# A change to a kernel

A Trainium2 kernel in raw Bass. Each change is traced through the code before it is run; then its result is given, and at the end why.

## The inputs

From the reference program:

~~~python
kernel_name = 'mk_vit_tower_d1_tok_img768_r4_ecd18a'
~~~

The reference program's inputs, by name, type and shape:

~~~text
x: float32 [2, 32, 128, 128]
L0_tok_conv_w: float32 [128, 32, 8, 8]
L0_tok_conv_b: float32 [128]
L0_tok_ln1_g: float32 [2, 128]
L0_tok_ln1_b: float32 [2, 128]
L0_tok_qkv_w: float32 [2, 128, 1536]
L0_tok_out_w: float32 [2, 512, 128]
L0_tok_out_b: float32 [2, 128]
L0_tok_ln2_g: float32 [2, 128]
L0_tok_ln2_b: float32 [2, 128]
L0_tok_ff1_w: float32 [2, 128, 512]
L0_tok_ff1_b: float32 [2, 512]
L0_tok_ff2_w: float32 [2, 512, 128]
L0_tok_ff2_b: float32 [2, 128]
L0_tok_lnf_g: float32 [128]
L0_tok_lnf_b: float32 [128]
L0_tok_head_w: float32 [128, 192]
L0_tok_head_b: float32 [192]
L0_attn_W_qkv: float32 [192, 576]
L0_attn_W_out: float32 [192, 192]
L0_attn_b_out: float32 [192]
L0_ffn_w_fc: float32 [768, 192]
L0_ffn_b_fc: float32 [768]
L0_ffn_w_proj: float32 [192, 768]
L0_ffn_b_proj: float32 [192]
L0_ffn_alpha_e: float32 [3]
L0_ffn_alpha_r: float32 [3]
~~~

## The kernel

This version passes the check below. Parts that the changes do not touch are left out, as marked.

~~~python
from contextlib import ExitStack
import numpy as np
import concourse.bass as bass
from concourse import mybir
F32 = mybir.dt.float32
F32R = mybir.dt.float32r
ALU = mybir.AluOpType
ACT = mybir.ActivationFunctionType
AX_X = mybir.AxisListType.X
P = 128
IMAGES, LAYERS = 2, 2
CHANNELS, SIDE, PATCH = 32, 128, 8
TOKENS = (SIDE // PATCH) ** 2
TILES = TOKENS // P
D = 128
KCONV = CHANNELS * PATCH * PATCH // P
HEADS, DH = 8, 64
INNER = HEADS * DH
PAIRS = INNER // P
FF = 512
FC = FF // P
E = 192
EC = 96
ECH = E // EC
EA, EB = 128, 64
HG = 6
KVW = EC + HG
H3, D3 = 12, 16
HMAX = 768
HC = HMAX // P
# ... lines 31 to 33 left out
HSEG, ESEG = HMAX // SEG, E // SEG
EPS_LN, EPS_Z = 1e-5, 1e-6
STEPS = IMAGES * LAYERS
COL = {}
# ... lines 38 to 49 left out
def build(nc, small, convb, norm_rows0, norm_rows1, ff_norm_rows0, ff_norm_rows1, embed0, patches1, qkv_w, rest_w, rows, mix, fc_w, proj_w,
          head_w, aqkv_w, aout_w, out):
    with ExitStack() as ctx:
        def sb(name, shape, dt=F32):
            return ctx.enter_context(nc.sbuf_tensor(name, shape, dt))
        def sem(name):
            return ctx.enter_context(nc.semaphore(name))
        def per_image(name, shape, dt=F32):
            return [sb(f"{name}{i}", shape, dt) for i in range(IMAGES)]
# ... lines 59 to 63 left out
        def col(name, n=0):
            at = P + KVW + COL[name][0] + n
# ... lines 66 to 74 left out
        aqkvw = sb("aqkvw", [P, ECH, 3 * E])
        fcw = sb("fcw", [P, ECH, HMAX])
        aqkvw_parts = parts("aqkvw", [P, ECH, 3 * E])
        fcw_parts = parts("fcw", [P, ECH, HMAX])
# ... lines 79 to 86 left out
        aoutw = sb("aoutw", [EC, ECH, E])
# ... lines 88 to 90 left out
        alpha_mask_e = sb("alpha_mask_e", [MIX, E + EB])
# ... lines 92 to 94 left out
        fcb = sb("fcb", [P, HC])
# ... lines 96 to 101 left out
        def ff2w(l, c):
            at = PAIRS * D + FF + c * D
            return restw[l][:, at:at + D]
        def bias_row(name, n=0, width=D):
            at = ROW[name] + n * width
            return rows_sb[:, at:at + width]
        x = per_image("x", [P, TILES, D])
        xb = per_image("xb", [P, TILES, D])
        h = per_image("h", [P, TILES, E])
        hb = per_image("hb", [P, TILES, E])
        stats = per_image("stats", [P, TILES, 9])
        stats3 = per_image("stats3", [P, TILES, 9])
        mv = per_image("mv", [P, TILES, 2])
        rstd = per_image("rstd", [P, TILES])
        xg = per_image("xg", [P, TILES, D])
        y = per_image("y", [P, TILES, D])
# ... lines 118 to 124 stand in the diff
        nqmax = per_image("nqmax", [P, TILES, HEADS])
        qsum = per_image("qsum", [P, TILES, HEADS])
        rqsum = per_image("rqsum", [P, TILES, HEADS])
# ... lines 128 to 146 left out
        hid3 = [patches1_sb[:, HC * i:HC * (i + 1), :] for i in range(IMAGES)]
        v3 = per_image("v3", [P, TILES, ECH, KVW])
        kv3 = per_image("kv3", [EC, ECH, KVW])
        den3 = per_image("den3", [P, TILES, H3])
        z3 = per_image("z3", [P, TILES, H3])
        qT3 = [patches1_sb[0:EC, IMAGES * HC + ECH * i:IMAGES * HC + ECH * (i + 1), :] for i in range(IMAGES)]
        attT3 = [qkvw[0][0:EC, i * ECH * TOKENS:(i + 1) * ECH * TOKENS].rearrange("p (c t) -> p c t", c=ECH)
# ... lines 154 to 157 left out
        bank = [ctx.enter_context(nc.psum_tensor(f"bank{i}", [P, 512], F32)) for i in range(8)]
        HROW_BANK = bank[6]
        CONV_BANK = [(bank[1], bank[5]), (bank[3], bank[6])]
        MIX_BANK = [bank[7], bank[0]]
        TURN1_BANK = [bank[4], bank[2], bank[3], bank[2]]
        TURN2_BANK = [bank[2], bank[6], bank[7], bank[4]]
        Q_BANK = [(bank[7], bank[1]), (bank[4], bank[3]), (bank[5], bank[1]), (bank[6], bank[2])]
        K_BANK = [(bank[5], bank[4]), (bank[6], bank[1]), (bank[3], bank[0]), (bank[3], bank[5])]
        KT_BANK = [(bank[2], bank[1]), (bank[0], bank[6]), (bank[4], bank[7]), (bank[5], bank[1])]
        QT_BANK = [(bank[5], bank[7]), (bank[0], bank[5]), (bank[3], bank[0]), (bank[7], bank[0])]
        ATT_BANK = [(bank[4], bank[3]), (bank[3], bank[7]), (bank[2], bank[2]), (bank[5], bank[2])]
        FF1_BANK = [(bank[4], bank[1]), (bank[7], bank[5]), (bank[4], bank[3]), (bank[5], bank[3])]
        FF2_BANK = [(bank[3], bank[0]), (bank[6], bank[4]), (bank[0], bank[7]), (bank[5], bank[4])]
        YK_BANK = [bank[4], bank[1], bank[4], bank[4]]
        VOUT_BANK = [(bank[2], bank[7]), (bank[2], bank[1])]
        CW_BANK = [bank[2], bank[6], bank[7], bank[3]]
        TURNF_BANK = [bank[6], bank[4]]
# ... lines 175 to 191 stand in the diff
            "rg", "rows", "small", "v0")}
        aqkv_weight_high, attention3_columns, attention3_ready, attention3_turned, attention_done, centred1 = (
            sem(n) for n in ("aqkv_weight_high", "attention3_columns", "attention3_ready", "attention3_turned", "attention_done", "centred1",))
        centred3, centred_last, coefficients_ready, context3_done, context3_ready, value_out_done = (
            sem(n) for n in ("centred3", "centred_last", "coefficients_ready", "context3_done", "context3_ready", "value_out_done",))
        value_out_ready_act, value_out_ready_dve, context_out_done, context_scaled_ready, conv_done, denominator3_ready = (
            sem(n) for n in ("value_out_ready_act", "value_out_ready_dve", "context_out_done", "context_scaled_ready", "conv_done", "denominator3_ready",))
        deviation1_ready, deviation2_ready, deviation3_ready, deviation4_ready, deviation_last_ready, fc3_done = (
            sem(n) for n in ("deviation1_ready", "deviation2_ready", "deviation3_ready", "deviation4_ready", "deviation_last_ready", "fc3_done",))
        ff1_done, ff1_weight_low, ff2_done, ff_in_high, ff_in_low, fc_mixed = (
            sem(n) for n in ("ff1_done", "ff1_weight_low", "ff2_done", "ff_in_high", "ff_in_low", "fc_mixed",))
        gelu3_ready, gelu_ready, h_and_proj_bias, h_mid, h_ready, head_done = (
            sem(n) for n in ("gelu3_ready", "gelu_ready", "h_and_proj_bias", "h_mid", "h_ready", "head_done",))
        head_in_ready, high3, high4, inverse3_ready, k_done, k_exp_ready = (
            sem(n) for n in ("head_in_ready", "high3", "high4", "inverse3_ready", "k_done", "k_exp_ready",))
        k_inverse_ready, k_max_ready, k_tokens_act, k_tokens_dve, k_turned, key_weight_high = (
            sem(n) for n in ("k_inverse_ready", "k_max_ready", "k_tokens_act", "k_tokens_dve", "k_turned", "key_weight_high",))
        key_weight_low0, keys_of_y_done, keys_of_y_ready_act, keys_of_y_ready_dve, last_turned, low3 = (
            sem(n) for n in ("key_weight_low0", "keys_of_y_done", "keys_of_y_ready_act", "keys_of_y_ready_dve", "last_turned", "low3",))
        low4, mean1_ready, mean2_ready, mean3_ready, mean4_ready, mean_last_ready = (
            sem(n) for n in ("low4", "mean1_ready", "mean2_ready", "mean3_ready", "mean4_ready", "mean_last_ready",))
        moments1_done, moments2_done, moments3_done, moments4_done, moments_done, moments_last_done = (
            sem(n) for n in ("moments1_done", "moments2_done", "moments3_done", "moments4_done", "moments_done", "moments_last_done",))
        normalised2, normalised4, numerators3_done, out3_done, out_ready, phi3_exp_ready = (
            sem(n) for n in ("normalised2", "normalised4", "numerators3_done", "out3_done", "out_ready", "phi3_exp_ready",))
        phi3_plus_one_ready, phi3_ready, proj3_done, proj_masks_ready, q3_columns, q3_turned = (
            sem(n) for n in ("phi3_plus_one_ready", "phi3_ready", "proj3_done", "proj_masks_ready", "q3_columns", "q3_turned",))
        q_columns_act, q_done, q_exp_ready, q_inverse_ready, q_max_ready, q_normalised = (
            sem(n) for n in ("q_columns_act", "q_done", "q_exp_ready", "q_inverse_ready", "q_max_ready", "q_normalised",))
        q_shifted, q_sum_ready, q_turned, qk3_done, query_weight_high, rest_high3 = (
            sem(n) for n in ("q_shifted", "q_sum_ready", "q_turned", "qk3_done", "query_weight_high", "rest_high3",))
        rest_high4, turned3, turned4, v3_done, v3_ready, x_and_ff2_bias = (
            sem(n) for n in ("rest_high4", "turned3", "turned4", "v3_done", "v3_ready", "x_and_ff2_bias",))
        x_mid, x_new, x_ready, xn_turned, y_high, y_low = (
            sem(n) for n in ("x_mid", "x_new", "x_ready", "xn_turned", "y_high", "y_low",))
        centred2, fc_weight_high, ff1_weight_high = sem("centred2"), sem("fc_weight_high"), sem("ff1_weight_high")
# ... lines 228 to 233 stand in the diff
        @block.sync
        def _(sp):
            def load(dst, src, name):
                sp.dma_start(dst, src).then_inc(loaded[name], 16)
# ... lines 238 to 255 left out
            load(aqkvw[:], aqkv_w, "aqkv")
            load_patches(8, 16, "patches1b")
            load(norm_rows_sb[1][:], norm_rows1.to_broadcast([P, GROW]), "rows")
            load(rows_sb[:], rows.to_broadcast([P, NROW]), "rows")
# ... lines 260 to 264 left out
            load(fcw[:], fc_w, "fc")
# ... lines 266 to 269 left out
            sp.wait_ge(out_ready, 2)
            store(0, 1)
            store(0, 0)
            sp.wait_ge(out_ready, 3)
            store(1, 0)
            sp.wait_ge(out_ready, 4)
# ... lines 276 to 278 left out
        def _(pe):
            def warm_up(dst, n):
                for _ in range(n):
                    mm = nc.tensor.matmul(dst[:, 0:E], ones[:, 0:P], ones[:], start=True, stop=True)
                return mm
            def conv(i, first, last):
                for c in range(first, last):
                    for t in range(TILES):
                        left = (embed_sb[:, c, D + t * P:D + (t + 1) * P] if i == 0
                                else patches1_sb[:, c, t * P:(t + 1) * P])
                        mm = nc.tensor.matmul(CONV_BANK[i][t][:, 0:D], left, embed_sb[:, c, 0:D],
# ... lines 290 to 293 left out
            def turn(dst, src):
                for t in range(TILES):
                    mm = nc.tensor.transpose(dst[:, t * P:(t + 1) * P], src[:, t, 0:D], ident)
                return mm
            def turn3(dst, dst_rest, src):
                for t in range(TILES):
                    nc.tensor.transpose(dst[:, t * P:(t + 1) * P], src[:, t, 0:EA], ident)
                    mm = nc.tensor.transpose(dst_rest[0:EB, t * P:(t + 1) * P], src[:, t, EA:E], ident)
                return mm
            def q_high(s, t):
                l, i = divmod(s, IMAGES)
                for part in range(2):
                    mm = nc.tensor.matmul(Q_BANK[s][t][:], yT_hi[i][:, t * P:(t + 1) * P],
# ... lines 307 to 312 left out
            def k_high(s, c):
                l, i = divmod(s, IMAGES)
                for part in range(2):
                    mm = nc.tensor.matmul(K_BANK[s][c // 2][:, (c % 2) * TOKENS:(c % 2 + 1) * TOKENS],
# ... lines 317 to 324 left out
            def turn_k(s, t, half):
                for c in (2 * half, 2 * half + 1):
                    mm = nc.tensor.transpose(KT_BANK[s][t][:, c * P:(c + 1) * P], kexp[:, c, t * P:(t + 1) * P], ident)
                return mm
            def turn_q(s, t):
                for c in range(PAIRS):
                    mm = nc.tensor.transpose(QT_BANK[s][t][:, c * P:(c + 1) * P], qn[:, t, c * P:(c + 1) * P], ident)
# ... lines 332 to 335 left out
            def value_out(l):
                for p in range(PAIRS):
                    for odd in range(2):
                        rows = slice(odd * DH, (odd + 1) * DH)
                        at = 2 * INNER + p * P
                        mm = nc.tensor.matmul(VOUT_BANK[l][odd][:, p * D:(p + 1) * D], qkvw[l][rows, at:at + P],
                                              outw(l, p)[rows, :], start=True, stop=True)
                return mm
            def context_out(s, half):
                for p in (2 * half, 2 * half + 1):
                    for odd in range(2):
                        n = 2 * p + odd
                        mm = nc.tensor.matmul(CW_BANK[s][odd * DH:(odd + 1) * DH, p * D:(p + 1) * D],
# ... lines 349 to 351 left out
            def attend(s, t, half):
                for c in (2 * half, 2 * half + 1):
                    mm = nc.tensor.matmul(ATT_BANK[s][t][:, 0:D], qT[:, t, c * P:(c + 1) * P], cw[:, c, :],
                                          start=(c == 0), stop=(c == PAIRS - 1))
                return mm
            def ff1_high(s, c):
                l, i = divmod(s, IMAGES)
                for part in range(2):
                    mm = nc.tensor.matmul(FF1_BANK[s][c // 2][:, (c % 2) * TOKENS:(c % 2 + 1) * TOKENS],
                                          ff1w_parts[l][part][:, c * P:(c + 1) * P], yT_hi[i][:],
                                          start=(part == 0), stop=False)
                return mm
# ... lines 364 to 367 left out
            def ff2(s, c):
                for t in range(TILES):
                    mm = nc.tensor.matmul(FF2_BANK[s][t][:, 0:D], hid[:, c, t * P:(t + 1) * P],
                                          ff2w(s // IMAGES, c), start=(c == 0), stop=(c == FC - 1))
                return mm
# ... lines 373 to 377 left out
            def mix_proj_masks():
                for c in range(HC):
                    at = c * (ESEG + 1)
                    mm = nc.tensor.matmul(MIX_BANK[1][:, at:at + ESEG + 1], mask_h[:, c * P:(c + 1) * P],
                                          alpha_eseg[:], start=True, stop=True)
                return mm
            def head_offset():
                return nc.tensor.matmul(HROW_BANK[:, 0:E], lnf_b_wide, headw[:], start=True, stop=True)
# ... lines 386 to 407 stand in the diff
                        mm = nc.tensor.matmul(CTX3_BANK[i][0:EC, c * KVW:(c + 1) * KVW],
                                              qk3[i][:, t, E + c * EC:E + (c + 1) * EC], v3[i][:, t, c, :],
                                              start=(t == 0), stop=(t == TILES - 1))
                return mm
            def turn_heads(dst, src):
                for t in range(TILES):
                    for c in range(ECH):
                        at = c * TOKENS + t * P
                        mm = nc.tensor.transpose(dst[0:EC, at:at + P], src[:, t, c * EC:(c + 1) * EC], ident)
                return mm
            def numerators3(i):
                for t in range(TILES):
                    for c in range(ECH):
                        at = (t * ECH + c) * KVW
                        mm = nc.tensor.matmul(NUM3_BANK[i][:, at:at + KVW], qT3[i][:, c, t * P:(t + 1) * P],
                                              kv3[i][:, c, :], start=True, stop=True)
                return mm
            def attend3(i, t):
                for c in range(ECH):
# ... lines 427 to 440 stand in the diff
            pe.wait_ge(consts_set, 1)
            warm_up(bank[0], 4)
            pe.wait_ge(loaded["embed0"], 16)
            conv(0, 0, 1)
            warm_up(bank[0], 2)
# ... lines 446 to 449 left out
            warm_up(bank[0], 2)
# ... lines 451 to 476 left out
            pe.wait_ge(y_high, 1)
            pe.wait_ge(key_weight_low0, 1)
# ... lines 479 to 485 stand in the diff
            k_high(0, 2)
            k_low(0, 1).then_inc(k_done, 1)
# ... lines 488 to 752 left out
            pe.wait_ge(gelu_ready, 16)
            ff2(3, 3).then_inc(ff2_done, 1)
# ... lines 755 to 762 stand in the diff
            turn(TURNF_BANK[1], xn[1]).then_inc(last_turned, 1)
            qk3_low(0, 1).then_inc(qk3_done, 1)
# ... lines 765 to 772 stand in the diff
            context3(0).then_inc(context3_done, 1)
            pe.wait_ge(centred3, 4)
            pe.wait_ge(q3_columns, 1)
            turn3(TURN3_BANK[1], TURN3_REST_BANK[1], xn[1]).then_inc(turned3, 1)
# ... lines 777 to 786 stand in the diff
            pe.wait_ge(attention3_columns, 1)
# ... lines 788 to 795 stand in the diff
            context3(1).then_inc(context3_done, 1)
            pe.wait_ge(normalised4, 2)
            pe.wait_ge(q3_columns, 2)
# ... lines 799 to 827 stand in the diff
            pe.wait_ge(gelu3_ready, 5)
            proj3(0, 4, 0).then_inc(proj3_done, 1)
            proj3(0, 4, 1).then_inc(proj3_done, 1)
# ... lines 831 to 854 stand in the diff
            proj3(1, 4, 0).then_inc(proj3_done, 1)
            proj3(1, 4, 1).then_inc(proj3_done, 1)
            pe.wait_ge(gelu3_ready, 12)
            proj3(1, 5, 0).then_inc(proj3_done, 1)
            proj3(1, 5, 1).then_inc(proj3_done, 1)
        @block.vector
        def _(dve):
            def moments(i, t, src):
                return nc.vector.bn_stats(stats[i][:, t, 0:6], src)
# ... lines 864 to 875 left out
            def normalise(i, t, src, width):
                return nc.vector.tensor_scalar(xn[i][:, t, 0:width], src[i][:, t, 0:width], mv[i][:, t, 0:1],
                                               rstd[i][:, t:t + 1], ALU.subtract, ALU.mult)
            def centre(i, t, src, width):
                return nc.vector.tensor_scalar(xn[i][:, t, 0:width], src[i][:, t, 0:width], mv[i][:, t, 0:1], None,
# ... lines 881 to 885 left out
            def low_part(lo, exact, hi):
                return nc.vector.tensor_tensor(lo, exact, hi.bitcast(F32), ALU.subtract)
# ... lines 888 to 899 left out
            def qk_low_part(l, half):
                at = slice(half * INNER, (half + 1) * INNER)
# ... lines 902 to 922 left out
            def evict(dst, src):
                return nc.vector.tensor_copy(dst, src)
# ... lines 925 to 948 left out
            def rest_low_part3(i, bankof):
                return low_part(yT3_rest[i][EB:P, :], bankof[0:EB, 0:TOKENS], yT3_rest[i][0:EB, :])
# ... lines 951 to 953 left out
            def context3_view(i):
                return CTX3_BANK[i][0:EC, 0:ECH * KVW].rearrange("p (c e) -> p c e", c=ECH)
            def context3_masked(i):
                return nc.vector.tensor_tensor(kv3[i][:, :, 0:EC], context3_view(i)[:, :, 0:EC],
                                               headmask[:, 0:EC].unsqueeze(1).to_broadcast([EC, ECH, EC]), ALU.mult)
            def context3_sums(i):
                return nc.vector.scalar_tensor_tensor(out=kv3[i][:, :, EC:KVW], in0=context3_view(i)[:, :, EC:KVW],
                                                      scalar=1.0,
                                                      in1=headmask[:, EC:KVW].unsqueeze(1).to_broadcast([EC, ECH, HG]),
# ... lines 963 to 965 left out
            def denominator3(i):
                return nc.vector.tensor_scalar(den3[i][:].rearrange("p t (c h) -> p (t c) h", c=ECH),
                                               num3(i)[:, :, EC:KVW], EPS_Z, None, ALU.add)
            def inverse3(i):
                return nc.vector.reciprocal(z3[i][:], den3[i][:])
            def attention3(i, t):
                return nc.vector.tensor_tensor(
                    att3[i][:, t, :].rearrange("p (c h d) -> p c h d", c=ECH, d=D3),
                    num3(i)[:, ECH * t:ECH * (t + 1), 0:EC].rearrange("p c (h d) -> p c h d", d=D3),
# ... lines 975 to 979 left out
            def add_ff3(i, t):
                return nc.vector.tensor_tensor(outs[i][:, t, :], PROJ3_BANK[i][t][:, 0:E], hb[i][:, t, :], ALU.add)
            nc.vector.memset(ones[:], 1.0).then_inc(consts_set, 1)
            nc.vector.memset(minus_half[:], -0.5).then_inc(consts_set, 1)
            for i in range(IMAGES):
                nc.vector.memset(stats[i][:, :, 6:8], 0.0).then_inc(consts_set, 1)
                nc.vector.memset(stats[i][:, :, 8:9], D * EPS_LN).then_inc(consts_set, 1)
# ... lines 987 to 997 stand in the diff
            moments(0, 1, CONV_BANK[0][1][:, 0:D]).then_inc(moments_done, 1)
# ... lines 999 to 1016 left out
            low_part(yT_lo[0][:], TURN1_BANK[0][:, 0:TOKENS], yT_hi[0][:]).then_inc(y_low, 1)
# ... lines 1018 to 1025 left out
            dve.wait_ge(consts_set, 1)
# ... lines 1027 to 1060 left out
            low_part(yT_lo[1][:], TURN1_BANK[1][:, 0:TOKENS], yT_hi[1][:]).then_inc(y_low, 1)
# ... lines 1062 to 1163 left out
            low_part(yT_lo[0][:], TURN1_BANK[2][:, 0:TOKENS], yT_hi[0][:]).then_inc(y_low, 1)
# ... lines 1165 to 1191 left out
            low_part(yT_lo[1][:], TURN1_BANK[3][:, 0:TOKENS], yT_hi[1][:]).then_inc(y_low, 1)
# ... lines 1193 to 1325 left out
            dve.wait_ge(x_new, 8)
            moments(1, 1, x[1][:, 1, :]).then_inc(moments_last_done, 1)
# ... lines 1328 to 1334 stand in the diff
            mean_and_variance(1, 1, stats).then_inc(mean_last_ready, 1)
            dve.wait_ge(mean_last_ready, 3)
# ... lines 1337 to 1358 left out
            dve.wait_ge(context3_done, 1)
            context3_masked(0).then_inc(context3_ready, 1)
# ... lines 1361 to 1368 stand in the diff
            denominator3(0).then_inc(denominator3_ready, 1)
            dve.wait_ge(denominator3_ready, 1)
# ... lines 1371 to 1393 left out
            context3_masked(1).then_inc(context3_ready, 1)
            context3_sums(1).then_inc(context3_ready, 1)
# ... lines 1396 to 1402 stand in the diff
            denominator3(1).then_inc(denominator3_ready, 1)
            dve.wait_ge(denominator3_ready, 2)
# ... lines 1405 to 1420 left out
            normalise(1, 0, h, E).then_inc(normalised4, 1)
# ... lines 1422 to 1429 stand in the diff
            dve.wait_ge(h_and_proj_bias, 1)
            add_ff3(0, 0).then_inc(out_ready, 1)
            dve.wait_ge(proj3_done, 12)
            add_ff3(0, 1).then_inc(out_ready, 1)
            dve.wait_ge(proj3_done, 23)
            dve.wait_ge(h_and_proj_bias, 2)
            add_ff3(1, 0).then_inc(out_ready, 1)
            dve.wait_ge(proj3_done, 24)
            add_ff3(1, 1).then_inc(out_ready, 1)
        @block.scalar
        def _(act):
            def evict(dst, src):
                return nc.scalar.activation(dst, src, ACT.Copy)
            def gain(i, bankof):
                return nc.scalar.activation(yT[i], bankof[:, 0:TOKENS], ACT.Copy, scale=col("lnf_g"))
            def k_exp(s, c):
                i = s % IMAGES
                return nc.scalar.activation(kexp[:, c, :], K_BANK[s][c // 2][:, (c % 2) * TOKENS:(c % 2 + 1) * TOKENS],
                                            ACT.Exp, bias=nkmax[i][:, c:c + 1], accum_out=ksum[i][:, c:c + 1])
# ... lines 1449 to 1457 left out
            def gelu(s, c):
                return nc.scalar.activation(hid[:, c, :], FF1_BANK[s][c // 2][:, (c % 2) * TOKENS:(c % 2 + 1) * TOKENS],
                                            ACT.Gelu, bias=col("ff1_b", s // IMAGES * FC + c))
# ... lines 1461 to 1466 left out
            def phi3_exp(i, t):
                return nc.scalar.activation(qk3e[i][:, t, :], QK3_BANK[i][t][:, 0:2 * E], ACT.Exp,
                                            scale=rstd[i][:, t:t + 1])
            def phi3_plus_one(i, t):
                return nc.scalar.activation(qk3p[i][:, t, :], QK3_BANK[i][t][:, 0:2 * E], ACT.Identity,
# ... lines 1472 to 1482 stand in the diff
            evict(x[0][:, 1, :], CONV_BANK[0][1][:, 0:D]).then_inc(x_ready, 1)
            act.wait_ge(loaded["qkv0k"], 16)
# ... lines 1485 to 1490 left out
            evict(aqkvw_parts[0][:, 1, :], aqkvw[:, 1, :]).then_inc(aqkv_weight_high, 1)
            act.wait_ge(k_max_ready, 1)
            k_exp(0, 0).then_inc(k_exp_ready, 1)
            evict(aqkvw_parts[0][:, 0, :], aqkvw[:, 0, :]).then_inc(aqkv_weight_high, 1)
# ... lines 1495 to 1607 left out
            evict(fcw_parts[0][:, 0, :], fcw[:, 0, :]).then_inc(fc_weight_high, 1)
            evict(fcw_parts[0][:, 1, :], fcw[:, 1, :]).then_inc(fc_weight_high, 1)
# ... lines 1610 to 1631 left out
            act.wait_ge(ff1_done, 16)
            gelu(3, 2).then_inc(gelu_ready, 1)
# ... lines 1634 to 1639 stand in the diff
            act.wait_ge(last_turned, 2)
            gain(1, TURNF_BANK[1]).then_inc(head_in_ready, 1)
# ... lines 1642 to 1645 left out
            act.wait_ge(v3_done, 2)
            v3_to_sbuf(0, 0).then_inc(v3_ready, 1)
            v3_to_sbuf(0, 1).then_inc(v3_ready, 1)
            act.wait_ge(q3_turned, 1)
# ... lines 1650 to 1655 stand in the diff
            phi3_exp(1, 0).then_inc(phi3_exp_ready, 1)
            act.wait_ge(attention3_turned, 1)
            evict(attT3[0].rearrange("p c t -> p (c t)"), AT3_BANK[0][0:EC, 0:ECH * TOKENS]).then_inc(attention3_columns, 1)
# ... lines 1659 to 1661 left out
            act.wait_ge(v3_done, 4)
            v3_to_sbuf(1, 0).then_inc(v3_ready, 1)
            v3_to_sbuf(1, 1).then_inc(v3_ready, 1)
            act.wait_ge(q3_turned, 2)
# ... lines 1666 to 1671 stand in the diff
            evict(attT3[1].rearrange("p c t -> p (c t)"), AT3_BANK[1][0:EC, 0:ECH * TOKENS]).then_inc(attention3_columns, 1)
            gelu3(0, 1).then_inc(gelu3_ready, 1)
            act.wait_ge(fc3_done, 4)
            gelu3(0, 2).then_inc(gelu3_ready, 1)
            gelu3(0, 3).then_inc(gelu3_ready, 1)
            act.wait_ge(fc3_done, 6)
            gelu3(0, 4).then_inc(gelu3_ready, 1)
# ... lines 1679 to 1684 stand in the diff
            act.wait_ge(fc3_done, 10)
            gelu3(1, 2).then_inc(gelu3_ready, 1)
            gelu3(1, 3).then_inc(gelu3_ready, 1)
            act.wait_ge(fc3_done, 12)
            gelu3(1, 4).then_inc(gelu3_ready, 1)
            gelu3(1, 5).then_inc(gelu3_ready, 1)
        @block.gpsimd
        def _(pool):
            def inverse_deviation(i):
                return nc.gpsimd.tensor_tensor(rstd[i][:], mv[i][:, :, 1], minus_half[:], ALU.pow)
            def low_part(lo, exact, hi):
                return nc.gpsimd.tensor_tensor(lo, exact, hi.bitcast(F32), ALU.subtract)
            def qk_low_part(l, half):
                at = slice(half * INNER, (half + 1) * INNER)
                return low_part(qkw_parts[l][1][:, at], qkvw[l][:, at], qkw_parts[l][0][:, at])
# ... lines 1700 to 1709 left out
            def mix_biases():
                b_fc = small_sb[:, P + KVW + COL["b_fc"][0]:P + KVW + COL["b_fc"][0] + HC]
                nc.gpsimd.tensor_tensor(fcb[:], proj_mix[:, :, ESEG], b_fc, ALU.mult)
                return nc.gpsimd.tensor_tensor(projb[:], projb[:], bias_row("b_proj", 0, E), ALU.mult)
            def mix_fc(c):
                view = fcw[:, c, :].rearrange("p (s n) -> p s n", n=SEG)
                return nc.gpsimd.tensor_tensor(view, view, fc_mix[:, c, :].unsqueeze(2).to_broadcast([P, HSEG, SEG]),
                                               ALU.mult)
            def mix_proj():
                for c in range(HC):
                    view = projw[:, c, :].rearrange("p (s n) -> p s n", n=SEG)
                    last = nc.gpsimd.tensor_tensor(view, view,
# ... lines 1722 to 1732 stand in the diff
            inverse_deviation(1).then_inc(deviation1_ready, 1)
            pool.wait_ge(loaded["rows"], 32)
# ... lines 1735 to 1741 left out
            low_part(aqkvw_parts[1][:, 0, :], aqkvw[:, 0, :], aqkvw_parts[0][:, 0, :])
# ... lines 1743 to 1746 left out
            low_part(ff1w_parts[0][1][:], ff1w(0), ff1w_parts[0][0][:]).then_inc(ff1_weight_low, 1)
# ... lines 1748 to 1772 left out
            low_part(ff1w_parts[1][1][:], ff1w(1), ff1w_parts[1][0][:]).then_inc(ff1_weight_low, 1)
# ... lines 1774 to 1783 left out
            low_part(fcw_parts[1][:, 0, :], fcw[:, 0, :], fcw_parts[0][:, 0, :])
# ... lines 1785 to 1787 left out
            pool.wait_ge(normalised2, 8)
            add_row(1, bias_row("ff2_b", 1)).then_inc(x_and_ff2_bias, 1)
# ... lines 1790 to 1796 stand in the diff
            pool.wait_ge(mean_last_ready, 4)
            inverse_deviation(1).then_inc(deviation_last_ready, 1)
# ... lines 1799 to 1809 left out
def _chunks(w, rows):
    return np.ascontiguousarray(w.reshape(w.shape[0] // rows, rows, w.shape[1]).transpose(1, 0, 2))
def _rows192(w):
    return np.stack([w[0:EA], np.concatenate([w[EA:E], w[EA:E]])], axis=1)
def kernel(**inputs):
# ... lines 1815 to 1817 left out
    T = "L0_tok_"
# ... lines 1819 to 1829 left out
    headmask[:EC, :EC] = np.kron(np.eye(HG, dtype=np.float32), np.ones((D3, D3), np.float32))
# ... lines 1831 to 1836 left out
    rows = np.concatenate([a[T + "out_b"].reshape(-1), a[T + "ff2_b"].reshape(-1), a[T + "head_b"],
                           a["L0_attn_b_out"], a["L0_ffn_b_proj"]])[None]
    rest = [np.concatenate([_chunks(a[T + "out_w"][l], P).reshape(P, -1), a[T + "ff1_w"][l],
# ... lines 1840 to 1863 left out
~~~

## The check

Each version is built for the chip and then run in the instruction-level simulator with its race detector on. The run must end, and the outputs must be finite and agree with the reference within bounds. A version can fail by a data race, a semaphore race, a deadlock, NaN or inf, wrong values, a read of memory that it has not written, or a refusal by the build. The simulator fills memory that was never written with NaN and refuses most reads of bytes that still belong to an earlier tile.

## Change 1, to the kernel above

~~~diff
--- before.py
+++ after.py
@@ -118,7 +118,8 @@
         xn = per_image("xn", [P, TILES, E])
         yT = [y[i][:].rearrange("p t n -> p (t n)") for i in range(IMAGES)]
         yT_hi, yT_lo = (per_image(f"yT_{part}", [P, TOKENS], F32R) for part in ("hi", "lo"))
-        yT3_hi, yT3_lo, yT3_rest = (per_image(f"yT3_{part}", [P, TOKENS], F32R) for part in ("hi", "lo", "rest"))
+        yT3_hi, yT3_lo, yT3_rest, rest3_copy = (
+            per_image(name, [P, TOKENS], F32R) for name in ("yT3_hi", "yT3_lo", "yT3_rest", "rest3_copy"))
         nkmax = per_image("nkmax", [P, PAIRS])
         ksum = per_image("ksum", [P, PAIRS])
         rksum = per_image("rksum", [P, PAIRS])
@@ -175,17 +176,17 @@
         HEAD_BANK = [bank[2], bank[7]]
         TURN3_BANK = [bank[2], bank[0]]
         TURN3_REST_BANK = [bank[7], bank[6]]
-        TURN4_BANK = [bank[3], bank[5]]
-        TURN4_REST_BANK = [bank[4], bank[1]]
-        V3_BANK = [bank[3], bank[0]]
+        TURN4_BANK = [bank[3], bank[1]]
+        TURN4_REST_BANK = [bank[4], bank[7]]
+        V3_BANK = [(bank[3], bank[0]), (bank[0], bank[5])]
         CTX3_BANK = [bank[1], bank[6]]
         Q3_BANK = [bank[6], bank[3]]
         NUM3_BANK = [bank[1], bank[6]]
         AT3_BANK = [bank[5], bank[1]]
         ATT3_BANK = [bank[2], bank[7]]
         QK3_BANK = [(bank[5], bank[1]), (bank[3], bank[7])]
-        PROJ3_BANK = [(bank[0], bank[3]), (bank[4], bank[5])]
-        FC3_BANK = [(bank[3], bank[2], bank[6]), (bank[5], bank[0], bank[0])]
+        PROJ3_BANK = [(bank[0], bank[4]), (bank[1], bank[7])]
+        FC3_BANK = [bank[3], bank[2], bank[6], bank[5], bank[3], bank[2]]
         loaded = {n: sem(f"loaded_{n}") for n in (
             "aout", "aqkv", "cb", "embed0", "embed1", "embed2", "embed3", "embed4", "fc", "head",
             "ff_norm0", "ff_norm1", "mix", "patches1a", "patches1b", "proj", "qkv0k", "qkv0q", "qkv1", "rest0", "rest1",
@@ -228,6 +229,7 @@
         q_columns_dve = sem("q_columns_dve")
         y_ready, y_turned = (
             sem(n) for n in ("y_ready", "y_turned",))
+        rest_low3, rest_low4 = sem("rest_low3"), sem("rest_low4")
         consts_set = sem("consts_set")
         stored = sem("stored")
         block = ctx.enter_context(nc.Block())
@@ -386,22 +388,36 @@
             def head(i, t):
                 return nc.tensor.matmul(HEAD_BANK[i][:, t * E:(t + 1) * E], yT[i][:, t * P:(t + 1) * P], headw[:],
                                         start=True, stop=True)
-            def rows192(dst, i, t, at, stages):
-                tile = slice(t * P, (t + 1) * P)
-                if "high" in stages:
-                    nc.tensor.matmul(dst, yT3_hi[i][:, tile], aqkvw_parts[0][:, 0, at], start=True, stop=False)
-                    mm = nc.tensor.matmul(dst, yT3_hi[i][:, tile], aqkvw_parts[1][:, 0, at], start=False, stop=False)
-                if "low" in stages:
-                    nc.tensor.matmul(dst, yT3_lo[i][:, tile], aqkvw_parts[0][:, 0, at], start=False, stop=False)
-                    nc.tensor.matmul(dst, yT3_rest[i][:, tile], aqkvw_parts[0][:, 1, at], start=False, stop=False)
-                    mm = nc.tensor.matmul(dst, yT3_rest[i][:, tile], aqkvw_parts[1][:, 1, at], start=False, stop=True)
-                return mm
-            def qk3_high(i, t):
-                return rows192(QK3_BANK[i][t][:, 0:2 * E], i, t, slice(0, 2 * E), ("high",))
+            def rows192(bank_of, i, at, n):
+                for t in range(TILES):
+                    for part in range(2):
+                        mm = nc.tensor.matmul(bank_of[t][:, 0:n], yT3_hi[i][:, t * P:(t + 1) * P],
+                                              aqkvw_parts[part][:, 0, at], start=(part == 0), stop=False)
+                return mm
+            def rows192_rest(bank_of, i, at, n):
+                for t in range(TILES):
+                    nc.tensor.matmul(bank_of[t][:, 0:n], yT3_rest[i][:, t * P:(t + 1) * P], aqkvw_parts[0][:, 1, at],
+                                     start=False, stop=False)
+                for t in range(TILES):
+                    rows, left = slice(t * EB, (t + 1) * EB), (yT3_rest, rest3_copy)[t]
+                    mm = nc.tensor.matmul(bank_of[t][:, 0:n], left[i][rows, t * P:(t + 1) * P],
+                                          aqkvw_parts[1][rows, 1, at], start=False, stop=False)
+                return mm
+            def rows192_low(bank_of, i, t, at, n):
+                return nc.tensor.matmul(bank_of[t][:, 0:n], yT3_lo[i][:, t * P:(t + 1) * P], aqkvw_parts[0][:, 0, at],
+                                        start=False, stop=True)
+            def qk3_high(i):
+                return rows192(QK3_BANK[i], i, slice(0, 2 * E), 2 * E)
+            def qk3_rest(i):
+                return rows192_rest(QK3_BANK[i], i, slice(0, 2 * E), 2 * E)
             def qk3_low(i, t):
-                return rows192(QK3_BANK[i][t][:, 0:2 * E], i, t, slice(0, 2 * E), ("low",))
-            def v3_rows(i, t):
-                return rows192(V3_BANK[i][:, t * E:(t + 1) * E], i, t, slice(2 * E, 3 * E), ("high", "low"))
+                return rows192_low(QK3_BANK[i], i, t, slice(0, 2 * E), 2 * E)
+            def v3_high_and_rest(i):
+                at = slice(2 * E, 3 * E)
+                rows192(V3_BANK[i], i, at, E)
+                return rows192_rest(V3_BANK[i], i, at, E)
+            def v3_low(i, t):
+                return rows192_low(V3_BANK[i], i, t, slice(2 * E, 3 * E), E)
             def context3(i):
                 for c in range(ECH):
                     for t in range(TILES):
@@ -427,14 +443,24 @@
                     mm = nc.tensor.matmul(ATT3_BANK[i][:, t * E:(t + 1) * E], attT3[i][:, c, t * P:(t + 1) * P],
                                           aoutw[:, c, :], start=(c == 0), stop=(c == ECH - 1))
                 return mm
-            def fc3(i, c):
-                at = slice(c * P, (c + 1) * P)
-                dst = FC3_BANK[i][c // 2][:, (c % 2) * TOKENS:(c % 2 + 1) * TOKENS]
-                nc.tensor.matmul(dst, fcw_parts[0][:, 0, at], yT3_hi[i][:], start=True, stop=False)
-                nc.tensor.matmul(dst, fcw_parts[1][:, 0, at], yT3_hi[i][:], start=False, stop=False)
-                nc.tensor.matmul(dst, fcw_parts[0][:, 0, at], yT3_lo[i][:], start=False, stop=False)
-                nc.tensor.matmul(dst, fcw_parts[0][:, 1, at], yT3_rest[i][:], start=False, stop=False)
-                return nc.tensor.matmul(dst, fcw_parts[1][:, 1, at], yT3_rest[i][:], start=False, stop=True)
+            def fc3_high(i, pair):
+                for c in (2 * pair, 2 * pair + 1):
+                    for part in range(2):
+                        mm = nc.tensor.matmul(FC3_BANK[c][:, 0:TOKENS], fcw_parts[part][:, 0, c * P:(c + 1) * P],
+                                              yT3_hi[i][:], start=(part == 0), stop=False)
+                return mm
+            def fc3_rest(i, pair):
+                for c in (2 * pair, 2 * pair + 1):
+                    nc.tensor.matmul(FC3_BANK[c][:, 0:TOKENS], fcw_parts[0][:, 1, c * P:(c + 1) * P], yT3_rest[i][:],
+                                     start=False, stop=False)
+                for odd in range(2):
+                    rows, c, right = slice(odd * EB, (odd + 1) * EB), 2 * pair + odd, (yT3_rest, rest3_copy)[odd]
+                    mm = nc.tensor.matmul(FC3_BANK[c][:, 0:TOKENS], fcw_parts[1][rows, 1, c * P:(c + 1) * P],
+                                          right[i][rows, :], start=False, stop=False)
+                return mm
+            def fc3_low(i, c):
+                return nc.tensor.matmul(FC3_BANK[c][:, 0:TOKENS], fcw_parts[0][:, 0, c * P:(c + 1) * P], yT3_lo[i][:],
+                                        start=False, stop=True)
             def proj3(i, c, t):
                 return nc.tensor.matmul(PROJ3_BANK[i][t][:, 0:E], hid3[i][:, c, t * P:(t + 1) * P], projw[:, c, :],
                                         start=(c == 0), stop=(c == HC - 1))
@@ -479,7 +505,7 @@
             k_high(0, 0)
             pe.wait_ge(y_low, 1)
             k_low(0, 0).then_inc(k_done, 1)
-            pe.wait_ge(consts_set, 14)
+            pe.wait_ge(consts_set, 12)
             q_high(0, 0)
             k_high(0, 1)
             q_low(0, 0).then_inc(q_done, 1)
@@ -755,8 +781,10 @@
             pe.wait_ge(centred3, 2)
             turn3(TURN3_BANK[0], TURN3_REST_BANK[0], xn[0]).then_inc(turned3, 1)
             pe.wait_ge(high3, 1)
-            qk3_high(0, 0)
-            qk3_high(0, 1)
+            qk3_high(0)
+            pe.wait_ge(rest_low3, 1)
+            pe.wait_ge(rest_high3, 2)
+            qk3_rest(0)
             pe.wait_ge(low3, 1)
             qk3_low(0, 0).then_inc(qk3_done, 1)
             pe.wait_ge(centred_last, 4)
@@ -765,8 +793,9 @@
             pe.wait_ge(head_in_ready, 2)
             head(1, 0).then_inc(head_done, 1)
             head(1, 1).then_inc(head_done, 1)
-            v3_rows(0, 0).then_inc(v3_done, 1)
-            v3_rows(0, 1).then_inc(v3_done, 1)
+            v3_high_and_rest(0)
+            v3_low(0, 0).then_inc(v3_done, 1)
+            v3_low(0, 1).then_inc(v3_done, 1)
             pe.wait_ge(phi3_ready, 2)
             turn_heads(Q3_BANK[0], qk3[0]).then_inc(q3_turned, 1)
             pe.wait_ge(v3_ready, 2)
@@ -777,10 +806,12 @@
             pe.wait_ge(context3_ready, 2)
             numerators3(0).then_inc(numerators3_done, 1)
             pe.wait_ge(high3, 2)
-            qk3_high(1, 0)
+            qk3_high(1)
+            pe.wait_ge(rest_low3, 2)
+            pe.wait_ge(rest_high3, 4)
+            qk3_rest(1)
             pe.wait_ge(low3, 2)
             qk3_low(1, 0).then_inc(qk3_done, 1)
-            qk3_high(1, 1)
             pe.wait_ge(attention3_ready, 2)
             turn_heads(AT3_BANK[0], att3[0]).then_inc(attention3_turned, 1)
             qk3_low(1, 1).then_inc(qk3_done, 1)
@@ -788,8 +819,9 @@
             pe.wait_ge(loaded["aout"], 16)
             attend3(0, 0).then_inc(out3_done, 1)
             attend3(0, 1).then_inc(out3_done, 1)
-            v3_rows(1, 0).then_inc(v3_done, 1)
-            v3_rows(1, 1).then_inc(v3_done, 1)
+            v3_high_and_rest(1)
+            v3_low(1, 0).then_inc(v3_done, 1)
+            v3_low(1, 1).then_inc(v3_done, 1)
             pe.wait_ge(phi3_ready, 4)
             turn_heads(Q3_BANK[1], qk3[1]).then_inc(q3_turned, 1)
             pe.wait_ge(v3_ready, 4)
@@ -799,29 +831,38 @@
             turn3(TURN4_BANK[0], TURN4_REST_BANK[0], xn[0]).then_inc(turned4, 1)
             pe.wait_ge(context3_ready, 4)
             numerators3(1).then_inc(numerators3_done, 1)
+            pe.wait_ge(high4, 1)
+            fc3_high(0, 0)
+            pe.wait_ge(rest_low4, 1)
+            pe.wait_ge(rest_high4, 2)
+            fc3_rest(0, 0)
             pe.wait_ge(low4, 1)
-            fc3(0, 0).then_inc(fc3_done, 1)
-            fc3(0, 1).then_inc(fc3_done, 1)
+            fc3_low(0, 0).then_inc(fc3_done, 1)
+            fc3_low(0, 1).then_inc(fc3_done, 1)
             pe.wait_ge(attention3_ready, 4)
             turn_heads(AT3_BANK[1], att3[1]).then_inc(attention3_turned, 1)
-            fc3(0, 2).then_inc(fc3_done, 1)
-            pe.wait_ge(gelu3_ready, 1)
-            proj3(0, 0, 0).then_inc(proj3_done, 1)
+            fc3_high(0, 1)
+            fc3_rest(0, 1)
+            fc3_low(0, 2).then_inc(fc3_done, 1)
+            fc3_low(0, 3).then_inc(fc3_done, 1)
             pe.wait_ge(attention3_columns, 2)
             attend3(1, 0).then_inc(out3_done, 1)
             attend3(1, 1).then_inc(out3_done, 1)
+            pe.wait_ge(gelu3_ready, 1)
+            proj3(0, 0, 0).then_inc(proj3_done, 1)
+            proj3(0, 0, 1).then_inc(proj3_done, 1)
             pe.wait_ge(gelu3_ready, 2)
-            proj3(0, 0, 1).then_inc(proj3_done, 1)
-            fc3(0, 3).then_inc(fc3_done, 1)
             proj3(0, 1, 0).then_inc(proj3_done, 1)
             proj3(0, 1, 1).then_inc(proj3_done, 1)
+            fc3_high(0, 2)
+            fc3_rest(0, 2)
+            fc3_low(0, 4).then_inc(fc3_done, 1)
+            fc3_low(0, 5).then_inc(fc3_done, 1)
             pe.wait_ge(gelu3_ready, 3)
             proj3(0, 2, 0).then_inc(proj3_done, 1)
             proj3(0, 2, 1).then_inc(proj3_done, 1)
             pe.wait_ge(gelu3_ready, 4)
             proj3(0, 3, 0).then_inc(proj3_done, 1)
-            fc3(0, 4).then_inc(fc3_done, 1)
-            fc3(0, 5).then_inc(fc3_done, 1)
             proj3(0, 3, 1).then_inc(proj3_done, 1)
             pe.wait_ge(normalised4, 4)
             turn3(TURN4_BANK[1], TURN4_REST_BANK[1], xn[1]).then_inc(turned4, 1)
@@ -831,24 +872,32 @@
             pe.wait_ge(gelu3_ready, 6)
             proj3(0, 5, 0).then_inc(proj3_done, 1)
             proj3(0, 5, 1).then_inc(proj3_done, 1)
+            pe.wait_ge(high4, 2)
+            fc3_high(1, 0)
+            pe.wait_ge(rest_low4, 2)
+            pe.wait_ge(rest_high4, 4)
+            fc3_rest(1, 0)
             pe.wait_ge(low4, 2)
-            fc3(1, 0).then_inc(fc3_done, 1)
-            fc3(1, 1).then_inc(fc3_done, 1)
-            pe.wait_ge(out_ready, 1)
-            fc3(1, 2).then_inc(fc3_done, 1)
-            fc3(1, 3).then_inc(fc3_done, 1)
+            fc3_low(1, 0).then_inc(fc3_done, 1)
+            fc3_low(1, 1).then_inc(fc3_done, 1)
+            fc3_high(1, 1)
+            fc3_rest(1, 1)
+            fc3_low(1, 2).then_inc(fc3_done, 1)
+            fc3_low(1, 3).then_inc(fc3_done, 1)
             pe.wait_ge(gelu3_ready, 7)
             proj3(1, 0, 0).then_inc(proj3_done, 1)
+            proj3(1, 0, 1).then_inc(proj3_done, 1)
             pe.wait_ge(gelu3_ready, 8)
-            proj3(1, 0, 1).then_inc(proj3_done, 1)
             proj3(1, 1, 0).then_inc(proj3_done, 1)
             proj3(1, 1, 1).then_inc(proj3_done, 1)
+            fc3_high(1, 2)
+            fc3_rest(1, 2)
+            fc3_low(1, 4).then_inc(fc3_done, 1)
+            fc3_low(1, 5).then_inc(fc3_done, 1)
             pe.wait_ge(gelu3_ready, 9)
             proj3(1, 2, 0).then_inc(proj3_done, 1)
             proj3(1, 2, 1).then_inc(proj3_done, 1)
             pe.wait_ge(gelu3_ready, 10)
-            fc3(1, 4).then_inc(fc3_done, 1)
-            fc3(1, 5).then_inc(fc3_done, 1)
             proj3(1, 3, 0).then_inc(proj3_done, 1)
             proj3(1, 3, 1).then_inc(proj3_done, 1)
             pe.wait_ge(gelu3_ready, 11)
@@ -987,11 +1036,9 @@
                 nc.vector.memset(stats3[i][:, :, 6:8], 0.0).then_inc(consts_set, 1)
                 nc.vector.memset(stats3[i][:, :, 8:9], E * EPS_LN).then_inc(consts_set, 1)
                 nc.vector.memset(v3[i][:, :, :, EC:KVW], 1.0).then_inc(consts_set, 1)
-            nc.vector.memset(aqkvw_parts[1][EB:P, 1, :].bitcast(F32), 0.0).then_inc(consts_set, 1)
-            nc.vector.memset(fcw_parts[1][EB:P, 1, :].bitcast(F32), 0.0).then_inc(consts_set, 1)
             dve.wait_ge(conv_done, 1)
             moments(0, 0, CONV_BANK[0][0][:, 0:D]).then_inc(moments_done, 1)
-            dve.wait_ge(consts_set, 14)
+            dve.wait_ge(consts_set, 12)
             dve.wait_ge(moments_done, 1)
             mean_and_variance(0, 0, stats).then_inc(mean1_ready, 1)
             dve.wait_ge(conv_done, 2)
@@ -1328,7 +1375,7 @@
             dve.wait_ge(turned3, 1)
             high_part3(0, TURN3_BANK[0]).then_inc(high3, 1)
             dve.wait_ge(rest_high3, 1)
-            rest_low_part3(0, TURN3_REST_BANK[0])
+            rest_low_part3(0, TURN3_REST_BANK[0]).then_inc(rest_low3, 1)
             dve.wait_ge(high3, 1)
             low_part3(0, TURN3_BANK[0]).then_inc(low3, 1)
             mean_and_variance(1, 0, stats).then_inc(mean_last_ready, 1)
@@ -1361,8 +1408,8 @@
             context3_sums(0).then_inc(context3_ready, 1)
             dve.wait_ge(turned3, 2)
             high_part3(1, TURN3_BANK[1]).then_inc(high3, 1)
-            dve.wait_ge(rest_high3, 2)
-            rest_low_part3(1, TURN3_REST_BANK[1])
+            dve.wait_ge(rest_high3, 3)
+            rest_low_part3(1, TURN3_REST_BANK[1]).then_inc(rest_low3, 1)
             dve.wait_ge(high3, 2)
             low_part3(1, TURN3_BANK[1]).then_inc(low3, 1)
             dve.wait_ge(numerators3_done, 1)
@@ -1396,7 +1443,7 @@
             dve.wait_ge(turned4, 1)
             high_part3(0, TURN4_BANK[0]).then_inc(high4, 1)
             dve.wait_ge(rest_high4, 1)
-            rest_low_part3(0, TURN4_REST_BANK[0])
+            rest_low_part3(0, TURN4_REST_BANK[0]).then_inc(rest_low4, 1)
             dve.wait_ge(high4, 1)
             low_part3(0, TURN4_BANK[0]).then_inc(low4, 1)
             dve.wait_ge(numerators3_done, 2)
@@ -1422,8 +1469,8 @@
             normalise(1, 1, h, E).then_inc(normalised4, 1)
             dve.wait_ge(turned4, 2)
             high_part3(1, TURN4_BANK[1]).then_inc(high4, 1)
-            dve.wait_ge(rest_high4, 2)
-            rest_low_part3(1, TURN4_REST_BANK[1])
+            dve.wait_ge(rest_high4, 3)
+            rest_low_part3(1, TURN4_REST_BANK[1]).then_inc(rest_low4, 1)
             dve.wait_ge(high4, 2)
             low_part3(1, TURN4_BANK[1]).then_inc(low4, 1)
             dve.wait_ge(proj3_done, 11)
@@ -1472,11 +1519,10 @@
                                             bias=ones[:, 0:1], scale=rstd[i][:, t:t + 1])
             def v3_to_sbuf(i, t):
                 return nc.scalar.activation(v3[i][:, t, :, 0:EC],
-                                            V3_BANK[i][:, t * E:(t + 1) * E].rearrange("p (n e) -> p n e", e=EC),
+                                            V3_BANK[i][t][:, 0:E].rearrange("p (n e) -> p n e", e=EC),
                                             ACT.Copy, scale=rstd[i][:, t:t + 1])
             def gelu3(i, c):
-                src = FC3_BANK[i][c // 2][:, (c % 2) * TOKENS:(c % 2 + 1) * TOKENS]
-                return nc.scalar.activation(hid3[i][:, c, :], src, ACT.Gelu_apprx_tanh, bias=fcb[:, c:c + 1])
+                return nc.scalar.activation(hid3[i][:, c, :], FC3_BANK[c][:, 0:TOKENS], ACT.Gelu_apprx_tanh, bias=fcb[:, c:c + 1])
             act.wait_ge(moments_done, 1)
             evict(x[0][:, 0, :], CONV_BANK[0][0][:, 0:D]).then_inc(x_ready, 1)
             act.wait_ge(moments_done, 2)
@@ -1634,6 +1680,8 @@
             gelu(3, 3).then_inc(gelu_ready, 1)
             act.wait_ge(turned3, 1)
             evict(yT3_rest[0][0:EB, :], TURN3_REST_BANK[0][0:EB, 0:TOKENS]).then_inc(rest_high3, 1)
+            act.wait_ge(rest_high3, 1)
+            evict(rest3_copy[0][EB:P, :], yT3_rest[0][0:EB, :].bitcast(F32)).then_inc(rest_high3, 1)
             act.wait_ge(qk3_done, 1)
             act.wait_ge(deviation3_ready, 1)
             phi3_exp(0, 0).then_inc(phi3_exp_ready, 1)
@@ -1650,6 +1698,8 @@
             evict(qT3[0].rearrange("p c t -> p (c t)"), Q3_BANK[0][0:EC, 0:ECH * TOKENS]).then_inc(q3_columns, 1)
             act.wait_ge(turned3, 2)
             evict(yT3_rest[1][0:EB, :], TURN3_REST_BANK[1][0:EB, 0:TOKENS]).then_inc(rest_high3, 1)
+            act.wait_ge(rest_high3, 3)
+            evict(rest3_copy[1][EB:P, :], yT3_rest[1][0:EB, :].bitcast(F32)).then_inc(rest_high3, 1)
             act.wait_ge(qk3_done, 3)
             act.wait_ge(deviation3_ready, 2)
             phi3_plus_one(1, 0).then_inc(phi3_plus_one_ready, 1)
@@ -1666,6 +1716,8 @@
             evict(qT3[1].rearrange("p c t -> p (c t)"), Q3_BANK[1][0:EC, 0:ECH * TOKENS]).then_inc(q3_columns, 1)
             act.wait_ge(turned4, 1)
             evict(yT3_rest[0][0:EB, :], TURN4_REST_BANK[0][0:EB, 0:TOKENS]).then_inc(rest_high4, 1)
+            act.wait_ge(rest_high4, 1)
+            evict(rest3_copy[0][EB:P, :], yT3_rest[0][0:EB, :].bitcast(F32)).then_inc(rest_high4, 1)
             act.wait_ge(fc3_done, 2)
             gelu3(0, 0).then_inc(gelu3_ready, 1)
             act.wait_ge(attention3_turned, 2)
@@ -1679,6 +1731,8 @@
             gelu3(0, 5).then_inc(gelu3_ready, 1)
             act.wait_ge(turned4, 2)
             evict(yT3_rest[1][0:EB, :], TURN4_REST_BANK[1][0:EB, 0:TOKENS]).then_inc(rest_high4, 1)
+            act.wait_ge(rest_high4, 3)
+            evict(rest3_copy[1][EB:P, :], yT3_rest[1][0:EB, :].bitcast(F32)).then_inc(rest_high4, 1)
             act.wait_ge(fc3_done, 8)
             gelu3(1, 0).then_inc(gelu3_ready, 1)
             gelu3(1, 1).then_inc(gelu3_ready, 1)
@@ -1722,11 +1776,11 @@
                                                    proj_mix[:, c, 0:ESEG].unsqueeze(2).to_broadcast([P, ESEG, SEG]),
                                                    ALU.mult)
                 return last
-            pool.wait_ge(consts_set, 14)
+            pool.wait_ge(consts_set, 12)
             pool.wait_ge(mean1_ready, 2)
             inverse_deviation(0).then_inc(deviation1_ready, 1)
             pool.wait_ge(aqkv_weight_high, 1)
-            low_part(aqkvw_parts[1][0:EB, 1, :], aqkvw[0:EB, 1, :], aqkvw_parts[0][0:EB, 1, :])
+            low_part(aqkvw_parts[1][:, 1, :], aqkvw[:, 1, :], aqkvw_parts[0][:, 1, :])
             pool.wait_ge(q_inverse_ready, 1)
             normalise_q(0, 0).then_inc(q_normalised, 1)
             pool.wait_ge(mean1_ready, 4)
@@ -1790,7 +1844,7 @@
             pool.wait_ge(mean_last_ready, 2)
             inverse_deviation(0).then_inc(deviation_last_ready, 1)
             pool.wait_ge(fc_weight_high, 2)
-            low_part(fcw_parts[1][0:EB, 1, :], fcw[0:EB, 1, :], fcw_parts[0][0:EB, 1, :])
+            low_part(fcw_parts[1][:, 1, :], fcw[:, 1, :], fcw_parts[0][:, 1, :])
             pool.wait_ge(mean3_ready, 2)
             inverse_deviation(0).then_inc(deviation3_ready, 1)
             add_row3(0, bias_row("b_out", 0, E))
~~~

### Trace

1. The diff, in order.
   - Buffers: new `rest3_copy` (two images, [P, 256] F32R, 2 KiB per partition in all).
   - Bank tables: `TURN4_BANK` is now (3, 1), `TURN4_REST_BANK` (4, 7), `V3_BANK` [(3, 0), (0, 5)], `PROJ3_BANK` [(0, 4), (1, 7)], and `FC3_BANK` is one list [3, 2, 6, 5, 3, 2] for both images.
   - Semaphores: new `rest_low3`, `rest_low4`.
   - PE helpers: `rows192`, `rows192_rest`, `rows192_low`, and `fc3_high`, `fc3_rest`, `fc3_low`. The low-weight products use 64 rows.
   - PE stream: `consts_set` 14 becomes 12. QK3 and V3 are split into high, rest and low. The fc3 sequence is rewritten with waits on `high4`, `rest_low4`, `rest_high4`, `low4`.
   - DVE: two memsets removed, 14 becomes 12, the `rest_low_part3` calls gain increments, and the image 1 waits go from 2 to 3.
   - ACT: `v3_to_sbuf` and `gelu3` read the new banks, and four copies into `rest3_copy` increment `rest_high3` or `rest_high4`.
   - Pool: 14 becomes 12, and the two weight `low_part` calls cover all 128 rows.

2. `consts_set`: can 12 be reached? Two memsets (`ones`, `minus_half`) plus five per image (two `stats`, two `stats3`, one `v3`) give 2 + 10 = 12. The removed two made 14. All three printed waits for the full count now say 12.

3. The removed memsets zeroed rows 64:128 of chunk 1 in the low weights. Who writes them now? `low_part(aqkvw_parts[1][:, 1, :], ...)` writes all 128 rows, and the fcw call does likewise. `_rows192` stacks w[128:192] twice, so rows 64:128 hold the same weights as rows 0:64. The ACT conversion of `aqkvw_parts[0][:, 1, :]` covers all rows too. The bytes have a writer.

4. Arithmetic of the rest. The full 128-row product gives w_hi times (rest_hi in rows 0:64, rest_lo in rows 64:128). The low weights times rest_hi use rows 0:64 of `yT3_rest` for t=0 and rows 64:128 of `rest3_copy` for t=1. ACT fills `rest3_copy[i][EB:P, :]` from `yT3_rest[i][0:EB, :]`. The sum is complete for both tiles. The two row tiles write `bank_of[0]` and `bank_of[1]`, different banks, so the Trainium skill's PSUM hazard of two row tiles in one bank does not arise. In `fc3_rest` the pairs (3, 2), (6, 5), (3, 2) also differ.

5. `rest_high3` counts: evict image 0 gives 1, copy gives 2, evict image 1 gives 3, copy gives 4, all from ACT, with ACT waiting on 1 and 3 before the copies. DVE waits 1 and 3, PE waits 2 and 4. `rest_high4` runs the same. Could a value be met by the wrong increment? There is one incrementing engine in order, so each value has one meaning.

6. QK3 and V3 banks. `qk3_high(0)` writes 5 and 1. `v3_high_and_rest(0)` writes 3 and 0, and `turn3(TURN3_BANK[1], ...)` reuses bank 0 after `v3_ready` 2, which covers both ACT reads. `qk3_high(1)` now writes bank 7 after `high3` 2, before `low3` 2. Is a head read of bank 7 still open? PE has passed `centred3` 4, which needs h[1], built from head(1), and `TURN3_REST_BANK[0]` was released by `rest_low3` 1. The low part still pending for image 1 reads bank 0, which QK3 does not write. V3 image 1 writes bank 0 after `low3` 2 and bank 5 after `attention3_columns` 1.

7. The fourth turn, image 0. PE issues `turn3(TURN4_BANK[0], TURN4_REST_BANK[0], xn[0])`, into banks 3 and 4, columns 0:256. DVE then runs:
   - `dve.wait_ge(turned4, 1)`, `high_part3(0, TURN4_BANK[0]).then_inc(high4, 1)`: high4 = 1
   - `dve.wait_ge(rest_high4, 1)`, `rest_low_part3(...)`: reads bank 4
   - `dve.wait_ge(high4, 1)`, `low_part3(0, TURN4_BANK[0]).then_inc(low4, 1)`: takes bank 3 again.

   The body of `low_part3` is left out. Its argument is the bank, and the printed forms `low_part(yT_lo[0][:], TURN1_BANK[0][:, 0:TOKENS], yT_hi[0][:])` and `rest_low_part3` both subtract from the bank's exact values.

8. What does PE write in that window? After `numerators3(1)` it runs `pe.wait_ge(high4, 1)` and `fc3_high(0, 0)`. For pair 0, c = 0, the destination is `FC3_BANK[0][:, 0:TOKENS]` = bank 3, columns 0:256, with start=True on part 0. That is the region the turn wrote. c = 1 is bank 2, whose attention output was consumed before `normalised4` 2.

9. Does another wait hold `fc3_high(0, 0)` until `low_part3` has read? The preceding waits are `normalised4` 2, `q3_columns` 2, `context3_ready` 4 and `high4` 1. `context3_ready` 4 comes from DVE `context3_sums(1)`, printed ahead of the `turned4` wait. `rest_low4` 1 and `low4` 1 are waited on only after `fc3_high`. The removed code waited `low4` 1 before its first fc3 matmul, with chunk 0 in bank 3 as well. Nothing orders the overwrite after the DVE read. Further, DVE must wait on ACT's `rest_high4` 1 and run `rest_low_part3` first, so the PE write tends to land before or during the read. The Trainium skill on PSUM says that a TensorE write and a VectorE access in one bank and quadrant raise a collision, so this is also a bank conflict.

10. Remaining fc3 places. Image 1 turns into banks 1 and 7 while `fc3_high(1, 0)` writes 3 and 2, released by `gelu3_ready` 6; no clash. Pair 1 of image 0 writes 6 and 5 after `attention3_ready` 4. Pair 2 writes 3 and 2 after `gelu3_ready` 2. `fc3_high(1, 1)` reuses 6 and 5 after gelus 3 and 4. PROJ3 image 0 uses 0 and 4 after `low4` 1, and image 1 uses 1 and 7 after `low4` 2. No count forms a cycle: each rest signal comes from ACT or DVE work that needs only the preceding turn.

11. Forecast. The one open place is bank 3 between `high4` 1 and `low4` 1: an unordered PE write against a DVE read of the same bytes. Wrong low parts could follow, but they are a consequence of that race, so the race detector should report first.

Verdict before the run: it fails with a data race (chance of passing: 4 in 100).

### Result

The version failed with a data race.

~~~text
PsumBankConflict: PSUM bank conflict (core 0): PE WRITE(bank3) and the earlier DVE READ(bank3) both use PSUM bank 3, partitions 0-31, and nothing orders them: the earlier instruction is DVE instruction #223 and engine PE is only synchronized with DVE instructions through #221.
Prior Instruction I-1270 : DVE TensorTensor wait:S[high4]>=1 out=[dt.float32r@yT3_lo0_set:[[256, 128], [1, 256]]] in=[dt.float32@bank3_set:[[512, 128], [1, 256]], dt.float32@yT3_hi0_set:[[256, 128], [1, 256]]] op=AluOpType.subtract  update:S[low4]++1
Current Instruction I-726 :  PE Matmult wait:S[high4]>=1 out=[dt.float32@bank3_set:[[512, 128], [1, 256]]] in=[dt.float32r@yT3_hi0_set:[[256, 128], [1, 256]], dt.float32r@fcw_hi_set:[[1536, 128], [1, 128]]] start_tensor_calc=True stop_tensor_calc=False tile_size=(128, 128) tile_position=(0, 0) 
~~~

## Trying a fix

Step 9 found this fault. In the message, PE I-726 is the first matmul of `fc3_high(0, 0)`, writing bank 3 behind `high4` 1, and DVE I-1270 is `low_part3(0, TURN4_BANK[0])`, #223. PE is synchronized only through #221. The repair tried here holds PE until `low4` 1, which I-1270 itself raises.

~~~diff
--- before.py
+++ after.py
@@ -832,5 +832,5 @@
             pe.wait_ge(context3_ready, 4)
             numerators3(1).then_inc(numerators3_done, 1)
-            pe.wait_ge(high4, 1)
+            pe.wait_ge(low4, 1)
             fc3_high(0, 0)
             pe.wait_ge(rest_low4, 1)
~~~

`low4` reaches 1 only when DVE's last read of bank 3 completes, and that read itself follows `high4` 1, so both bank and operand are ready. The signal needs the fourth turn and ACT's `rest_high4` 1, neither of which needs a later PE instruction, so no cycle arises. No count or bank changes. For image 1 the turn uses banks 1 and 7 while `fc3_high(1, 0)` writes 3 and 2. The remaining risk is a hidden fault at a left-out line. Chance of passing: 88 in 100.

The patched version passed the check.

The pass confirms that holding `fc3_high(0, 0)` until `low4` 1 removes the conflict; the patched version was not run on a chip. It cures the fault. It gives up, for image 0, the overlap of those four matmuls with the DVE low parts, bank 2's chunk 1 included, while image 1 keeps its early start on `high4` 2. A wait placed before chunk 0 alone, with chunk 1 issued first, is another place to mend.

## Why change 1 failed

The deciding rule is that of the Trainium skill's PSUM page: accesses by two engines to one bank and quadrant must be ordered. A semaphore orders only what precedes its increment, so `high4` covers the first DVE read and not the second. Before the change, `pe.wait_ge(low4, 1)` stood ahead of `fc3(0, 0)`.

On a chip. By that page the unordered pair is exposed to a collision error and wrong reads. An overwrite before the read would also spoil the low part. Neither was run.

The trace in hindsight. The forecast was right. Steps 7 to 9 decided it, placing the `fc3_high(0, 0)` write between the two DVE reads of bank 3. Step 7 leaned on the left-out body of `low_part3`; the message settles that point by showing the read of bank 3.

Step 10 is false in "needs only the preceding turn". The ACT copy behind `rest_high4` 3 stands after `gelu3(0, 5)`, so it also needs `fc3_done` 6, which PE issues before the second fourth turn. No cycle follows.

Step 1 is too wide in "The low-weight products use 64 rows". Only the chunk 1 products do; `rows192` and `fc3_high` still use all 128 rows of the chunk 0 low weights.

Step 6 treats bank 7 for `qk3_high(1)` but leaves out its bank 3, whose V3 reads are covered by `v3_ready` 2. Its account of h[1] and step 8's bank 2 release rest partly on left-out lines.

To carry over. When a consumer is split so that its first matmul starts on an earlier semaphore, check that each access by another engine to its destination PSUM bank and quadrants, which the old wait covered, is still ordered before that matmul by some wait.
